# A change to a kernel

A Trainium2 kernel in raw Bass. Each change is traced through the code before it is run; then its result is given, and at the end why.

## The inputs

The reference program's inputs, by name, type and shape:

~~~text
x: float32 [6250, 256]
src: int32 [106250]
dst: int32 [106250]
L0_gnn_W1: float32 [256, 256]
L0_gnn_b1: float32 [256]
L0_gnn_W2: float32 [256, 256]
L0_gnn_b2: float32 [256]
L0_mix_W_qkv: float32 [256, 384]
L0_mix_W_out: float32 [128, 256]
L0_mix_b_out: float32 [256]
L0_ffn_W1: float32 [256, 1024]
L0_ffn_b1: float32 [1024]
L0_ffn_Wg: float32 [1024, 8]
L0_ffn_bg: float32 [8]
L0_ffn_Wd: float32 [8, 1024, 256]
L0_ffn_bd: float32 [8, 256]
L1_gnn_W_self: float32 [256, 256]
L1_gnn_W_neigh: float32 [256, 256]
L1_gnn_b: float32 [256]
L1_mix_w_qkv: float32 [256, 768]
L1_mix_b_qkv: float32 [768]
L1_mix_norm_g: float32 [256]
L1_mix_norm_b: float32 [256]
L1_mix_w_fc1: float32 [256, 768]
L1_mix_b_fc1: float32 [768]
L1_mix_w_fc2: float32 [768, 256]
L1_mix_b_fc2: float32 [256]
L1_ffn_sW1: float32 [256, 256]
L1_ffn_sb1: float32 [256]
L1_ffn_sW2: float32 [256, 128]
L1_ffn_sb2: float32 [128]
L1_ffn_sW3: float32 [128, 256]
L1_ffn_sb3: float32 [256]
L1_ffn_eW1: float32 [4, 256, 128]
L1_ffn_eb1: float32 [4, 128]
L1_ffn_eW2: float32 [4, 128, 64]
L1_ffn_eb2: float32 [4, 64]
L1_ffn_eW3: float32 [4, 64, 256]
L1_ffn_eb3: float32 [4, 256]
L1_ffn_gW: float32 [256, 4]
L1_ffn_gb: float32 [4]
~~~

## The kernel

This version passes the check below. Parts that the changes do not touch are left out, as marked.

~~~python
import itertools
from contextlib import ExitStack
import concourse.bass as bass
from concourse import mybir
F32 = mybir.dt.float32
BF16 = mybir.dt.bfloat16
I32 = mybir.dt.int32
ALU = mybir.AluOpType
ACT = mybir.ActivationFunctionType
AX = mybir.AxisListType
P = 128
N = 6250
D = 256
E = 106250
T = -(-N // P)
# ... lines 16 to 20 left out
RING = 16
# ... lines 22 to 24 left out
NE = 8
HC = HID // P
REG = (T + 1) * P
JUNK = NE * REG
ZERO = JUNK + P
# ... lines 30 to 35 left out
    def __init__(self, eng, sem, per=0):
        self.eng, self.sem, self.per, self.base, self.k = eng, sem, per, 0, 0
# ... lines 38 to 45 left out
class Step:
    def __init__(self, sem, depth=2):
        self.sem, self.depth = sem, depth
    def after(self, t):
        return self.sem, t + 1 + self.depth
    def room(self, t):
        return self.sem, t + 1
# ... lines 53 to 66 left out
def build(nc, A, out):
    with ExitStack() as ctx:
# ... lines 69 to 71 left out
        def sem(name, keep=False):
            s = nc.alloc_semaphore(name=name)
            if not keep:
                stage_sems.append(s)
            return s
# ... lines 77 to 82 left out
        XN = sb("XN", [P, T * D])
        AR = sb("AR", [P, T * D + T * (D + 1)])
        ACC = AR[:, 0:T * D]
# ... lines 86 to 90 left out
        work = sb("work", [P, 2048])
# ... lines 92 to 97 left out
        ident = sb("ident", [P, P])
# ... lines 99 to 105 left out
        dinv = sb("dinv", [P, T])
# ... lines 107 to 113 left out
        ps = [ctx.enter_context(nc.psum_tensor(f"ps{b}", [P, 512], F32)) for b in range(8)]
# ... lines 115 to 138 left out
        def stats_of(v, x, s_chain):
            def part(t, b):
                v.bn_stats(mv[:, bass.ds(t, 1), :].rearrange("p t c -> p (t c)"), x[:, bass.ds(t * D, D)]).then_inc(s_chain, 1)
# ... lines 142 to 190 left out
        g0 = wreg[:, 1024:1536].rearrange("p (c n) -> p c n", c=2)
# ... lines 192 to 200 left out
        LG = [0, 4, 12, 24, 36, T]
        KG = [0, 12, 24, 36, 44, T - 1]
        XC = [(q, min(q + 4, T)) for q in range(0, T, 4)]
        XA = 4
# ... lines 205 to 219 left out
        def steps(prefix, names):
            return [Step(sem(prefix + n)) for n in names.split()]
        def col(t):
            return bass.ds(t * D, D)
        def to_table(sp, n, h, s_tab):
            with sp.Fori(0, T) as i:
                sp.wait_ge(*h.after(i))
                sp.dma_start(table[n][bass.ds(i * P, P), :], ACC[:, bass.ds(i * D, D)]).then_inc(s_tab, 16)
            sp.wait_ge(s_tab, T * 16)
        with nc.Block() as block:
            s_x = [sem(f"x_in{q}") for q in range(5)]
            s_es, s_ed, s_sp, s_dp, s_cst, s_iota = (sem(n) for n in ("src_in", "dst_in", "src_pad", "dst_pad", "consts", "iotas"))
            s_oh, s_hs, s_pf, s_ci, s_cn, s_lb, s_sh = (sem(n) for n in "one_hot hist prefix chunk counted lower shifted".split())
            s_cg = [sem(f"chunk_row{b}") for b in range(CG)]
            s_vr = [sem(f"visit_rows{k}") for k in range(VC)]
            s_ds, s_tot, s_cv, s_vf, s_vt = (sem(n) for n in ("ds", "tot", "cv", "vf", "vt"))
            s_key, s_srt = sem("sort_key"), sem("sorted")
            s_at, s_ad, s_v0, s_lnf, s_ve, s_sl = (sem(n) for n in ("at", "ad", "v0", "lnf", "ve", "sl"))
            s_ln, s_tp, s_xt, s_mm, s_kc, s_hc = (sem("a_" + n) for n in "ln tp xt mm kc hc".split())
            s_w, s_wc, s_sa, s_sd, s_tab = (sem("a_" + n) for n in "w wc scaled_a scaled_v tab".split())
            s_km, s_p, s_sub, s_ex, s_dv = (sem("c_" + n) for n in "km p sub ex dinv".split())
            @block.sync
            def _(sp):
# ... lines 243 to 251 left out
                def x_group(q):
                    t0, t1 = LG[q], min(LG[q + 1], T - 1)
                    sp.dma_start(xv[:, t0:t1, :], A["x"][t0 * P:t1 * P, :].rearrange("(t p) d -> p t d", p=P)).then_inc(s_x[q], 16)
# ... lines 255 to 271 left out
                def to_table0(t):
# ... lines 273 to 276 left out
                    sp.dma_start(table[0][t * P:(t + 1) * P, :], ACC[:, t * D:(t + 1) * D]).then_inc(s_tab, 16)
# ... lines 278 to 290 left out
            def _(g):
                g.memset(e_i[:, 1, KC - 1, :], PAD_DST).then_inc(s_cst, 1)
                g.memset(e_i[:, 0, KC - 1, :], 0).then_inc(s_cst, 1)
                g.memset(XN[:, (T - 1) * D:T * D], 0.0).then_inc(s_cst, 1)
# ... lines 295 to 302 left out
                g.memset(ident[:, :], 0.0).then_inc(s_cst, 1)
# ... lines 304 to 316 left out
                for t in range(T):
                    if t >= CG:
                        g.wait_ge(s_cn, t - CG + 1)
                    g.indirect_dma_start(out=cgat[t % CG], out_offset=None, in_=dst_pad,
                                         in_offset=bass.IndirectOffsetOnAxis(ap=cidx[:, t:t + 1].bitcast(I32), axis=0)).then_inc(s_cg[t % CG], 16)
# ... lines 322 to 329 left out
            def _(a):
# ... lines 331 to 334 left out
                def h_copy(t):
                    a.wait_ge(s_kc, t + 1)
                    a.copy(ACC[:, t * D:(t + 1) * D], ps[5 + t % 3][:, 0:D]).then_inc(s_hc, 1)
                def scale(ts):
                    for t in ts:
# ... lines 340 to 342 left out
                        a.activation(h, h, ACT.Copy, scale=dinv[:, t:t + 1]).then_inc(s_sa, 1)
# ... lines 344 to 347 left out
                for t in range(T + 3):
                    if t + 3 < T:
                        ln(t + 3)
                    if t < T:
# ... lines 352 to 354 left out
                        a.copy(xT[t % 3], ps[t % 2][:, 0:D]).then_inc(s_xt, 1)
# ... lines 356 to 360 left out
                for j in range(XA):
                    t0, t1 = XC[j]
                    a.wait_ge(s_sub, j + 1)
                    a.activation(Kt[:, t0:t1, :], Kt[:, t0:t1, :], ACT.Exp).then_inc(s_ex, 1)
            @block.tensor
            def _(pe):
# ... lines 367 to 375 left out
                def search(t):
# ... lines 377 to 383 left out
                    if t == 43:
                        pe.wait_ge(s_key, 1)
                        for q, rep in enumerate((key, cnt0, first0, iota[:, 0:T])):
                            pe.transpose(ps[3][0:T, q * P:(q + 1) * P], rep, ident[:, :]).then_inc(s_srt, 1)
# ... lines 388 to 411 left out
                for c in range(2):
                    ins = pe.transpose(ps[3][:, c * P:(c + 1) * P], wq[:, c, :], ident[:, :])
# ... lines 414 to 416 left out
                pe.transpose(ps[1][:, 0:P], kmax, ident[:, :]).then_inc(s_p, 1)
                pe.wait_ge(s_km, 2)
                pe.matmul(ps[1][:, P:2 * P], nmat, ident[:, :], start=True, stop=True).then_inc(s_p, 1)
                def visit_list(k):
# ... lines 421 to 423 left out
                    for a in range(2):
                        pe.transpose(ps[(0, 2)[k % 2]][:, a * P:a * P + P], vst[:, (2 * (k % 2) + a) * P:(2 * (k % 2) + a + 1) * P],
                                     ident[:, :]).then_inc(s_vt, 1)
                pe.wait_ge(s_hc, T)
                for k in range(VC):
                    if 1 <= k <= XA:
                        pe.wait_ge(s_ex, k)
                        for t in range(*XC[k - 1]):
# ... lines 432 to 434 left out
            def _(v):
# ... lines 436 to 463 left out
                def stats(t):
                    if t in LG:
                        v.wait_ge(s_x[LG.index(t)], 32 if t == LG[4] else 16)
                    v.bn_stats(mv[:, t, :], XN[:, t * D:(t + 1) * D]).then_inc(s_sl, 1)
# ... lines 468 to 480 left out
                def search(t):
# ... lines 482 to 523 left out
                    if t == 43:
                        t49 = gsml[:, T:2 * T]
                        link(v.tensor_scalar(t49, deg[:, :], 1.0, None, ALU.add))
                        rsqrt(v, link, t49, dinv[:, :], gsml[:, 0:T], T)
# ... lines 528 to 551 left out
                for t in range(T + 2):
# ... lines 553 to 557 left out
                    for g, t0, t1 in ((2, 2, 8), (3, 12, 18), (4, 23, 30)):
                        if t0 <= t < t1:
                            for u in range(LG[g] + 2 * (t - t0), min(LG[g] + 2 * (t - t0) + 2, LG[g + 1])):
                                stats(u)
                        if t == t1:
# ... lines 563 to 576 left out
                for t0, t1 in XC[0:XA + 1]:
                    v.tensor_tensor(Kt[:, t0:t1, :], Kt[:, t0:t1, :], kmax.unsqueeze(1).broadcast_to([P, t1 - t0, P]), ALU.add).then_inc(s_sub, 1)
# ... lines 579 to 586 left out
                for k in range(VC):
                    for t in left[3 * k:3 * k + 3]:
                        h = ACC[:, t * D:(t + 1) * D]
                        v.tensor_scalar(h, h, dinv[:, t:t + 1], None, ALU.mult).then_inc(s_sd, 1)
# ... lines 591 to 593 left out
                    at = 2 * (k % 2) * P
                    v.tensor_copy(vst[:, at:at + P], e_i[:, 0, k, :]).then_inc(s_vf, 1)
                    v.tensor_scalar(vst[:, at + P:at + 2 * P], e_i[:, 1, k, :], tv[:, k:k + 1], None, ALU.add).then_inc(s_vf, 1)
# ... lines 597 to 603 left out
        def turns(first, last, side, visit):
            for i in range(first, last):
                x0, x1 = bound(i), bound(i + 1)
                for q in range(max(x1 - x0, QN)):
                    if q < QN:
                        side(i, q)
                    if x0 + q < x1:
                        visit(x0 + q)
                side(i, QN)
        def has(t):
            return 0 <= t < T
        b_row, b_row2 = bias_rows[:, 0:D], bias_rows[:, D:2 * D]
        LAG = 11
        MSLOTS = ((0, 2, 4, 6, 7, 8), (9, 11, 13, 15, 16, 17))
        xr = [free(4096 + b * D, D) for b in range(3)]
        FOLD_DVE = [(9, 1), (9, 6), (9, 11), (9, 16), (10, 4)]
        FOLD_PE = [(9, 4), (9, 9), (9, 14), (10, 2)]
        def x1_of(t):
            return free(t % 16 * D, D)
        def mixed(i):
            if LAG <= i <= 2 * LAG - 2:
                return [2 * (i - LAG), 2 * (i - LAG) + 1]
            return [i - 1] if 2 * LAG - 1 <= i <= T else []
        def mix_steps(i, q, k):
            return [m for n, m in enumerate(mixed(i)) if MSLOTS[n][k] == q]
        r_row, r_xT = work[:, 0:D], work[:, 2 * D:3 * D]
        b_z = gates[:, 512:768]
        b_x1, b_xT = work[:, D:2 * D], work[:, 3 * D:4 * D]
        hot = [mring[:, :], gates[:, 0:4 * P], work[:, 1024:1536], work[:, 1536:2048]]
        s_gr = [sem(f"b_g{u}") for u in range(RING // 2)]
        s_mv, s_av, s_abs, s_hot = (sem("b_" + n) for n in "visit added abs hot".split())
        row, tp, xt, gm, rb, r, bz, bx1, bw, btp, bxt, bmm, bh = (
            Step(sem("b_" + n), 1) for n in "row tp xt gm rb r z x1 w btp bxt mm h".split())
# ... lines 637 to 643 stand in the diff
            @block.sync
            def _(sp):
                load_bias(sp, b_row, A["L0_gnn_b1"], s_bias)
                load_bias(sp, b_row2, A["L0_mix_b_out"], s_bias)
                def x_tile(s):
                    if s == T - 1:
                        sp.dma_start(xr[s % 3][0:LAST], A["x"][(T - 1) * P:N, :]).then_inc(s_x[s % 3], 16)
                    else:
                        t = loads(mybir.EngineType.SP, slot[0:1, s:s + 1], T - 2)[0]
                        sp.dma_start(xr[s % 3], A["x"][bass.ds(t * P, P), :]).then_inc(s_x[s % 3], 16)
                x_tile(0)
                x_tile(1)
                for s in range(T):
                    if s + 2 < T:
                        if s > 0:
                            sp.wait_ge(*bw.after(s - 1))
                        x_tile(s + 2)
                    sp.wait_ge(*bh.after(s))
                    t = loads(mybir.EngineType.SP, slot[0:1, s:s + 1], T - 1)[0]
                    sp.dma_start(table[1][bass.ds(t * P, P), :], ACC[:, bass.ds(t * D, D)]).then_inc(s_tab, 16)
                sp.wait_ge(s_tab, T * 16)
            @block.gpsimd
# ... lines 666 to 673 stand in the diff
            def _(a):
# ... lines 675 to 681 stand in the diff
                    ins.then_inc(s_abs, 1)
                    a.wait_ge(s_abs, Q + 1)
                    a.activation(hot[Q % 4], hot[Q % 4], ACT.Relu, scale=-1.0, bias=one[:, :]).then_inc(s_hot, 1)
                def visit(x):
                    if x % 4 == 3 and x // 4 + 3 < VIS // 4:
                        one_hot(x // 4 + 3)
                def side(i, q):
                    s, j = i - 1, XA + i
                    if q == 1 and j < len(XC):
                        if i > 0:
                            a.wait_ge(s_ks, i)
                        a.activation(Kt[:, XC[j][0]:XC[j][1], :], Kt[:, XC[j][0]:XC[j][1], :], ACT.Exp).then_inc(s_ke, 1)
                    for m in mix_steps(i, q, 0):
                        t = loads(mybir.EngineType.Activation, slot[0:1, m:m + 1], T - 1)[0]
                        a.wait_ge(*tp.room(m))
                        a.copy(r_row, XN[:, bass.ds(t * D, D)]).then_inc(row.sem, 1)
                    for m in mix_steps(i, q, 2):
                        a.wait_ge(*tp.after(m))
                        a.wait_ge(*gm.room(m))
                        a.copy(r_xT, ps[4][:, 0:D]).then_inc(xt.sem, 1)
                    if q == 9 and has(s):
                        a.wait_ge(*btp.after(s))
                        a.wait_ge(*bmm.room(s))
                        a.copy(b_xT, ps[7][:, 0:D]).then_inc(bxt.sem, 1)
                for Q in range(3):
                    one_hot(Q)
                turns(0, T + 1, side, visit)
            @block.tensor
            def _(pe):
                start(pe, tp, gm, btp, bmm)
                def visit(x):
# ... lines 713 to 725 stand in the diff
                        pe.wait_ge(s_kv, 1)
                        for c in range(2):
                            ins = pe.transpose(ps[4][:, c * P:(c + 1) * P], pxn[:, c * P:(c + 1) * P], ident[:, :])
                    if n == 1:
                        pe.wait_ge(s_kv, 2)
                        for c in range(2):
                            ins = pe.matmul(ps[6][:, 0:P], wv[:, c, :], pxT[:, c, :], start=c == 0, stop=c == 1)
                    if n == 2:
                        pe.wait_ge(s_kv, 3)
                        ins = pe.matmul(ps[4][:, 0:D], cT, wout, start=True, stop=True)
                    if n == 3:
                        pe.wait_ge(s_kv, 4)
                        for c in range(2):
                            ins = pe.matmul(ps[6][:, c * D:(c + 1) * D], wqT[:, c * P:(c + 1) * P], m1, start=True, stop=True)
                    ins.then_inc(s_kp, 1)
                def side(i, q):
                    s, j = i - 1, XA + i
                    if q in (6, 12) and j < len(XC):
                        pe.wait_ge(s_ke, i + 1)
                        t0, t1 = XC[j]
                        for t in range(t0 if q == 6 else t0 + 2, min(t1, t0 + 2) if q == 6 else t1):
                            ins = context(pe, t)
                            if t == T - 1:
                                ins.then_inc(s_kp, 1)
                    if (i, q) in FOLD_PE:
                        fold(FOLD_PE.index((i, q)))
                    for m in mix_steps(i, q, 1):
                        pe.wait_ge(*row.after(m))
                        pe.wait_ge(*r.room(m))
                        pe.transpose(ps[4][:, 0:P], r_row[:, 0:P], ident[:, :])
                        pe.transpose(ps[4][:, P:D], r_row[:, P:D], ident[:, :]).then_inc(tp.sem, 1)
                    if q == 5 and has(s):
                        pe.wait_ge(*bx1.after(s))
                        pe.wait_ge(*bh.room(s))
                        pe.transpose(ps[7][:, 0:P], b_x1[:, 0:P], ident[:, :])
                        pe.transpose(ps[7][:, P:D], b_x1[:, P:D], ident[:, :]).then_inc(btp.sem, 1)
                    for m in mix_steps(i, q, 3):
                        pe.wait_ge(*xt.after(m))
                        pe.wait_ge(s_kv, 5)
                        for c in range(2):
                            ins = pe.matmul(ps[4][:, D:2 * D], r_xT[:, c * P:(c + 1) * P], g0[:, c, :], start=c == 0, stop=c == 1)
                        ins.then_inc(gm.sem, 1)
                    if q == 13 and has(s):
                        pe.wait_ge(*bxt.after(s))
                        for c in range(2):
                            ins = pe.matmul(ps[7][:, D:2 * D], b_xT[:, c * P:(c + 1) * P], w2[:, c, :], start=c == 0, stop=c == 1)
                        ins.then_inc(bmm.sem, 1)
                turns(0, T + 1, side, visit)
            @block.vector
            def _(v):
                start(v, rb, r, bz, bx1, bw, bh)
                held = {}
# ... lines 778 to 786 stand in the diff
                            v.tensor_tensor(acc, acc, pair(y), ALU.add).then_inc(s_av, 1)
                def tile_of(t):
                    return loads(mybir.EngineType.DVE, slot[0:1, t:t + 1], T - 1)[0]
                link = Chain(v, s_kl)
                def fold(n):
                    v.wait_ge(s_kp, n + 1)
                    if n == 0:
                        link(v.reciprocal(nmax, ps[6][:, 0:1]))
                        link(v.tensor_scalar(pxn, ps[4][:, 0:D], nmax, 32.0 ** -0.5, ALU.mult, ALU.mult))
# ... lines 796 to 801 left out
                    if n == 3:
                        link(v.tensor_copy(m1, ps[4][:, 0:D]))
                    if n == 4:
                        link(v.tensor_copy(wreg[:, 1024:1536], ps[6][:, :]))
                    v.sem_inc(s_kv, 1)
                def side(i, q):
                    s = i - 1
                    if q == 10 and XA + i + 1 < len(XC):
                        t0, t1 = XC[XA + i + 1]
                        v.tensor_tensor(Kt[:, t0:t1, :], Kt[:, t0:t1, :], kmax.unsqueeze(1).broadcast_to([P, t1 - t0, P]), ALU.add).then_inc(s_ks, 1)
                    if (i, q) in FOLD_DVE:
                        fold(FOLD_DVE.index((i, q)))
                    if q == 1 and has(s):
                        held["s"] = tile_of(s)
                        v.wait_ge(s_bias, 2 * 16)
                        v.wait_ge(s_av, bound(s + 1) if s < T - 1 else VIS)
                        v.wait_ge(*bx1.after(s - 1))
                        v.scalar_tensor_tensor(b_z, ACC[:, bass.ds(held["s"] * D, D)], dinv[:, bass.ds(held["s"], 1)], b_row, ALU.mult,
                                               ALU.add).then_inc(bz.sem, 1)
                    if q == 2 and has(s):
                        v.wait_ge(*bz.after(s))
                        v.wait_ge(*btp.room(s))
                        v.wait_ge(*bw.room(s))
                        v.scalar_tensor_tensor(b_x1, b_z, 0.0, XN[:, bass.ds(held["s"] * D, D)], ALU.max, ALU.add).then_inc(bx1.sem, 1)
                    if q == 6 and has(s):
                        v.wait_ge(*bx1.after(s))
                        v.wait_ge(s_x[s % 3], 16 * (s // 3 + 1))
                        if s >= 16:
                            v.wait_ge(*r.after(s - 16))
                        v.tensor_tensor(x1_of(s), b_x1, xr[s % 3], ALU.add).then_inc(bw.sem, 1)
                    for m in mix_steps(i, q, 4):
                        v.wait_ge(*bw.after(m))
                        v.tensor_tensor(x1_of(m), x1_of(m), b_row2, ALU.add).then_inc(rb.sem, 1)
                    for m in mix_steps(i, q, 5):
                        at = XN[:, bass.ds(tile_of(m) * D, D)]
                        v.wait_ge(*gm.after(m))
                        v.wait_ge(*rb.after(m))
                        v.tensor_tensor(at, x1_of(m), ps[4][:, D:2 * D], ALU.add).then_inc(r.sem, 1)
                    if q == 17 and has(s):
                        v.wait_ge(*bmm.after(s))
                        v.tensor_scalar(ACC[:, bass.ds(held["s"] * D, D)], ps[7][:, D:2 * D], dinv[:, bass.ds(held["s"], 1)], None,
                                        ALU.mult).then_inc(bh.sem, 1)
                turns(0, T + 1, side, visit)
        ff1 = wreg[:, 0:2048].rearrange("p (c n) -> p c n", c=2)
        b1row = wreg[:, 2048:2048 + HID]
        wg = wreg[:, 3072:3072 + HC * NE].rearrange("p (k n) -> p k n", n=NE)
        bgr, i8 = wreg[:, 3136:3144], wreg[:, 3144:3152]
        ltri = wreg[:, 3152:3152 + P]
        ones = wreg[:, 3280:3280 + P]
        valid, junk_row = wreg[:, 3408:3408 + T], wreg[:, 3457:3457 + T]
        cnt = wreg[:, 3506:3514]
        pcol = wreg[:, 3514:3515]
        HR0 = 20736
        hr = [AR[:, HR0 + b * HID:HR0 + (b + 1) * HID] for b in range(3)]
        hT = AR[:, HR0 + 3 * HID:HR0 + 4 * HID]
        bdtab = AR[:, HR0:HR0 + NE * D]
        XW0 = 16384
        XW = [AR[:, XW0 + b * HC * D:XW0 + (b + 1) * HC * D] for b in range(2)]
        XH, XHT = AR[:, 12544:12544 + HID], AR[:, 13568:13568 + HID]
        xy = AR[:, 14592:14592 + D]
        xbd = [AR[:, 14848 + b * D:14848 + (b + 1) * D] for b in range(2)]
        xoff, xexp = work[0:1, 1840:1840 + NB1].bitcast(I32), work[0:1, 1880:1880 + NB1].bitcast(I32)
        dq, av8, xkey, xsel = (work[:, 1920 + 8 * q:1928 + 8 * q] for q in range(4))
        avm, xkm = (work[:, 1952 + q:1953 + q] for q in range(2))
        xall = work[:, 1960:1960 + BLK]
# ... lines 867 to 869 left out
        def wd_of(e):
            return AR[:, e * HC * D:(e + 1) * HC * D] if e < WDN else XW[e - WDN]
        def has_block(k):
            return 0 <= k < NB1
        f_row, f_xT, zbuf = work[:, 0:D], work[:, D:2 * D], work[:, 1536:1536 + D]
        hot = [mring[:, :], work[:, 512:1024], work[:, 1024:1536]]
        banks = [0, 1, 2, 5]
        l8, key8, sel8, rnk8 = (work[:, 1792 + 8 * q:1800 + 8 * q] for q in range(4))
        m1x, km, posv = (work[:, 1824 + q:1825 + q] for q in range(3))
# ... lines 879 to 905 left out
        s_gr = [sem(f"f_g{u}") for u in range(RING // 2)]
        s_mv, s_av, s_abs, s_hot = (sem("f_" + n) for n in "visit added abs hot".split())
        srow, ftp, fxt, ffm, fhb, fgl, ft8, fht, flg, fsl, fpf, fps = (
            Step(sem("f_" + n), 1) for n in "srow tp xt mm hb gl t8 ht lg sl pf pos".split())
        s_w, s_k, s_kc, s_ns, s_sl, s_ps = (sem("f_" + n) for n in "w k kc norm route place".split())
# ... lines 911 to 913 left out
        xt8, xcp, xmm, xyb = (Step(sem("x_" + n), 1) for n in "t8 cp mm yb".split())
        s_pk, s_xh, s_xy, s_ti, s_zr, s_z = (sem("x_" + n) for n in "pick rows y_out tail_i zero_row zeros".split())
        s_xw = [sem(f"x_wd{b}") for b in range(2)]
        s_tz = sem("x_tail_zero")
        with nc.Block() as block:
            @block.sync
            def _(sp):
# ... lines 921 to 930 left out
                for i in range(T + 4):
                    k = i - 12
                    if has_block(k):
                        sp.wait_ge(s_pk, NPICK * (k + 1))
                        at = sp.value_load(xoff[0:1, k:k + 1], min_val=0, max_val=JUNK - P)
# ... lines 936 to 939 left out
                        sp.dma_start(XH, h_sorted[bass.ds(at, P), :]).then_inc(s_xh, 16)
                        sp.wait_ge(xmm.sem, k)
                        sp.dma_start(XW[k % 2].rearrange("p (k n) -> p k n", n=D),
                                     A["L0_ffn_Wd"][bass.ds(e, 1)].rearrange("e (k p) n -> p (e k) n", p=P)).then_inc(s_xw[k % 2], 16)
                        sp.wait_ge(xyb.sem, k)
                        sp.dma_start(xbd[k % 2], A["L0_ffn_bd"][bass.ds(e, 1)].rearrange("e n -> (e n)").partition_broadcast(P)
# ... lines 946 to 963 left out
            def _(g):
# ... lines 965 to 975 left out
                def visit(x):
                    u = x % RING
                    if x >= RING and x % 2 == 0:
                        g.wait_ge(s_mv, (x + 2 - RING) // 2)
                    g.indirect_dma_start(out=rows[:, u * D:(u + 1) * D], out_offset=None, in_=table[1],
                                         in_offset=bass.IndirectOffsetOnAxis(ap=src_idx[:, x:x + 1], axis=0)).then_inc(s_gr[u // 2], 16)
                def side(i, q):
                    f = i - 6
                    if q == 6 and has(f):
                        g.wait_ge(*fps.after(f))
                        g.wait_ge(*fgl.after(f))
                        g.indirect_dma_start(out=h_sorted, out_offset=bass.IndirectOffsetOnAxis(ap=idx_stage[:, f % 3:f % 3 + 1], axis=0),
                                             in_=hr[f % 3], in_offset=None).then_inc(s_sc[f % 3], 16)
                    if q == 17 and i == T:
                        g.wait_ge(s_mv, VIS // 2)
                        g.memset(zrow, 0.0).then_inc(s_zr, 1)
                turns(0, T + 6, side, visit)
                g.wait_ge(s_ti, 1)
                g.wait_ge(s_zr, 1)
                for e in range(NE):
                    g.indirect_dma_start(out=h_sorted, out_offset=bass.IndirectOffsetOnAxis(ap=tail_i[:, e:e + 1], axis=0),
# ... lines 997 to 1001 left out
            def _(a):
                start(a, fgl, fht)
                def one_hot(Q):
                    if Q >= 3:
                        a.wait_ge(s_mv, 2 * Q - 4)
                    for k in range(4):
                        ins = a.activation(hot[Q % 3][:, k * P:(k + 1) * P], iota[:, :], ACT.Abs, scale=-1.0,
                                           bias=dst_rel[:, 4 * Q + k:4 * Q + k + 1])
                    ins.then_inc(s_abs, 1)
                    a.wait_ge(s_abs, Q + 1)
                    a.activation(hot[Q % 3], hot[Q % 3], ACT.Relu, scale=-1.0, bias=one[:, :]).then_inc(s_hot, 1)
                def visit(x):
                    if x % 4 == 3 and x // 4 + 2 < VIS // 4:
                        one_hot(x // 4 + 2)
                def side(i, q):
                    f, k = i - 3, i - 13
                    if q == 11 and has_block(k):
                        a.wait_ge(*xt8.after(k))
                        a.wait_ge(*xmm.room(k))
                        a.copy(XHT[:, 0:512], ps[3][:, :])
                        a.copy(XHT[:, 512:1024], ps[4][:, :]).then_inc(xcp.sem, 1)
# ... lines 1023 to 1025 left out
                    if q == 16 and has(f):
                        a.wait_ge(*ft8.after(f))
                        a.wait_ge(*flg.room(f))
                        a.copy(hT[:, 0:512], ps[3][:, :])
                        a.copy(hT[:, 512:1024], ps[4][:, :]).then_inc(fht.sem, 1)
# ... lines 1031 to 1033 left out
                turns(0, T + 5, side, visit)
            @block.tensor
            def _(pe):
                start(pe, ftp, ffm, ft8, flg, fpf, xt8, xmm)
                pe.wait_ge(s_k, 8)
                def visit(x):
                    Q = x // 4
                    if x % 4 == 0:
                        pe.wait_ge(s_hot, Q + 1)
                    if x % 2 == 0:
                        if x >= 2 * len(banks):
                            pe.wait_ge(s_av, x + 2 - 2 * len(banks))
                        pe.wait_ge(s_gr[x % RING // 2], x // RING * 32 + 32)
                    ins = pe.matmul(pair(x), hot[Q % 3][:, x % 4 * P:(x % 4 + 1) * P],
                                    rows[:, x % RING * D:(x % RING + 1) * D], start=True, stop=True)
                    if x % 2 == 1:
                        ins.then_inc(s_mv, 1)
                def side(i, q):
                    s, f, b = i - 2, i - 3, i - 13
                    if q in (9, 10) and has_block(b):
# ... lines 1054 to 1059 left out
                        for k in range(4 * (q - 9), 4 * (q - 8)):
                            ins = pe.transpose(ps[3 + k // 4][:, k % 4 * P:(k % 4 + 1) * P], XH[:, k * P:(k + 1) * P], ident[:, :])
# ... lines 1062 to 1093 left out
                    if q == 8 and has(s):
# ... lines 1095 to 1097 left out
                        pe.transpose(ps[7][:, D + P:2 * D], f_row[:, P:D], ident[:, :]).then_inc(ftp.sem, 1)
# ... lines 1099 to 1113 left out
            def _(v):
                start(v, srow, fxt, fhb, fsl, fps, xyb)
                link = Chain(v, s_kc)
                held = {}
# ... lines 1118 to 1125 left out
                def visit(x):
                    if x % RING == 0:
                        held["cols"] = loads(mybir.EngineType.DVE, acc_at[0:1, x:x + RING], (T - 1) * D)
                    if x % 2 == 1:
                        v.wait_ge(s_mv, x // 2 + 1)
                        for y in (x - 1, x):
                            acc = ACC[:, bass.ds(held["cols"][y % RING], D)]
                            if y > 0:
                                v.wait_ge(s_av, y)
                            v.tensor_tensor(acc, acc, pair(y), ALU.add).then_inc(s_av, 1)
                def tile_of(t):
                    return loads(mybir.EngineType.DVE, slot[0:1, t:t + 1], T - 1)[0]
                def residual(s, k):
                    if k > 0 or s > 0:
                        v.wait_ge(s_ns, NS * s + k)
                    if k == 0:
# ... lines 1142 to 1144 left out
                        v.wait_ge(s_av, bound(s + 1) if s < T - 1 else VIS)
                        v.scalar_tensor_tensor(zbuf, ACC[:, bass.ds(t * D, D)], dinv[:, bass.ds(t, 1)], b_row, ALU.mult,
                                               ALU.add).then_inc(s_ns, 1)
                    elif k == 1:
                        v.scalar_tensor_tensor(held["x"], zbuf, 0.0, held["x"], ALU.max, ALU.add).then_inc(s_ns, 1)
                    elif k < NORM + 2:
                        norm(v, k - 2, held["x"], n_stats, n_w).then_inc(s_ns, 1)
                    else:
                        v.wait_ge(*ftp.room(s))
                        v.tensor_scalar(f_row, held["x"], n_w[:, 0:1], n_w[:, 3:4], ALU.subtract, ALU.mult).then_inc(s_ns, 1)
# ... lines 1155 to 1176 left out
                def place(f, k):
# ... lines 1178 to 1190 left out
                    if k == 4:
                        v.tensor_copy(pos_all[:, bass.ds(tile_of(f), 1)], idx_stage[:, f % 3:f % 3 + 1]).then_inc(s_ps, 1)
# ... lines 1193 to 1213 left out
                def side(i, q):
# ... lines 1215 to 1262 left out
        with nc.Block() as block:
            s_v, s_a, s_bp, s_bt, s_bd = (sem("e_" + n) for n in "v a bp table bd".split())
            mxg, sm = gsml[:, 0:T], gsml[:, T:2 * T]
            c1, c2, ex, y = steps("e_", "c1 c2 ex y")
            t8 = Step(sem("e_t8"), 4)
# ... lines 1268 to 1270 left out
            def _(sp):
                load_bias(sp, bdtab, A["L0_ffn_bd"].rearrange("e n -> (e n)"), s_bd)
                sp.wait_ge(s_bt, 1)
                for t in range(NB2 + 3):
                    if t < NB2:
                        at = sp.value_load(hoff[0:1, t:t + 1], min_val=0, max_val=ZERO)
                        sp.wait_ge(*t8.room(t))
                        sp.dma_start(hL[t % 4], h_sorted[bass.ds(at, P), :]).then_inc(s_hl[t % 4], 16)
# ... lines 1279 to 1285 left out
            def _(a):
# ... lines 1287 to 1289 left out
                for t in range(NB2):
# ... lines 1291 to 1293 left out
                    a.copy(bT[b][:, 512:1024], ps[2 * b + 1][:, :]).then_inc(c2.sem, 1)
            @block.tensor
            def _(pe):
                start(pe, t8, ex)
                pe.wait_ge(s_bp, 1)
                for q in range(3):
                    pe.transpose(ps[7][0:1, q * P:(q + 1) * P], bcol[4 + q], ident[:, :]).then_inc(s_bp, 1)
# ... lines 1301 to 1303 left out
                def p_ex(t):
                    at = pe.value_load(eoff[0:1, t:t + 1], min_val=0, max_val=XW0 + HC * D)
# ... lines 1306 to 1323 left out
            def _(v):
# ... lines 1325 to 1376 left out
                def v_y(t):
                    at = v.value_load(doff[0:1, t:t + 1], min_val=0, max_val=(NE - 1) * D)
# ... lines 1379 to 1381 left out
                    v.tensor_tensor(yb[t % 2], ps[4 + t % 2][:, 0:D], bdtab[:, bass.ds(at, D)], ALU.add).then_inc(y.sem, 1)
# ... lines 1383 to 1428 left out
        with nc.Block() as block:
            xt, mm, tb = steps("h_", "xt mm tb")
            row, gr, tp = (Step(sem("h_" + n), 4) for n in "row gr tp".split())
            ya = Step(sem("h_ya"), YG)
            s_yg = [sem(f"h_yg{b}") for b in range(YG)]
            s_w, s_sl, s_n, s_nf, s_one, s_tab, s_bs, s_k = (sem("h_" + n) for n in "w sl n nf one tab bs k".split())
# ... lines 1435 to 1465 left out
            def _(g):
# ... lines 1467 to 1472 left out
                for t in range(T):
                    g.wait_ge(*ya.room(t))
                    g.indirect_dma_start(out=yg[t % YG], out_offset=None, in_=y_sorted,
                                         in_offset=bass.IndirectOffsetOnAxis(ap=pos_all[:, t:t + 1], axis=0)).then_inc(s_yg[t % YG], 16)
# ... lines 1477 to 1487 left out
            def _(a):
                start(a, row, tb)
                def a_tb(t):
                    a.wait_ge(*mm.after(t))
                    a.copy(ACC[:, t * D:(t + 1) * D], ps[2 + t % 2][:, 0:D]).then_inc(tb.sem, 1)
                for t in range(T):
                    a.wait_ge(s_nf, t // HG + 1)
                    a.wait_ge(*gr.room(t))
                    a.activation(x3[t % 4][:, 0:D], XN[:, t * D:(t + 1) * D], ACT.Identity, bias=nmr[:, t:t + 1],
                                 scale=rstd[:, t:t + 1]).then_inc(row.sem, 1)
# ... lines 1498 to 1570 left out
        t1 = ACC[:, 2048:2560].rearrange("p (c n) -> p c n", c=2)
# ... lines 1572 to 1687 left out
        s_mv, s_av, s_abs, s_hota, s_hotv = (sem("j_" + n) for n in "visit added abs hot_a hot_v".split())
        row, tp, xt, gm, w2s, mh, tn, hx, f1, f2, o = (Step(sem("j_" + n), 1) for n in "row tp xt gm w2 mh tn hx f1 f2 o".split())
        s_gl = sem("j_gl")
        srow, ftp, fxt, gt, lg, e1, pr, e2, l1a, l1, r1, l2, wg, wt, wtc, bw, mu, r2, l3, ad = (
# ... lines 1692 to 1699 left out
        with nc.Block() as block:
# ... lines 1701 to 1717 left out
            def _(a):
# ... lines 1719 to 1728 left out
                def mix_row(t):
                    at = loads(mybir.EngineType.Activation, slot[0:1, t:t + 1], T - 1)[0]
# ... lines 1731 to 1733 left out
                def side(i, q):
# ... lines 1735 to 1782 left out
                def visit(x):
# ... lines 1784 to 1789 left out
            def _(pe):
                start(pe, tp, gm, tn, f1, f2, ftp, gt, l1a, l1, l2, wt, bw, l3)
                def visit(x):
                    u, Q = x % RING, x // 4
# ... lines 1794 to 1814 left out
                def side(i, q):
# ... lines 1816 to 1890 left out
            def _(v):
# ... lines 1892 to 1894 left out
                held = {}
# ... lines 1896 to 1900 left out
                def visit(x):
# ... lines 1902 to 1986 left out
                def side(i, q):
# ... lines 1988 to 2052 left out
~~~

## The check

Each version is built for the chip and then run in the instruction-level simulator with its race detector on. The run must end, and the outputs must be finite and agree with the reference within bounds. A version can fail by a data race, a semaphore race, a deadlock, NaN or inf, wrong values, a read of memory that it has not written, or a refusal by the build. The simulator fills memory that was never written with NaN and refuses most reads of bytes that still belong to an earlier tile. The race detector takes semaphore waits and drains, with what follows from them, as order. Queue order serves between TensorE's matmuls and transposes, except in the row-tile case below; on another engine it does not order a compute instruction's write after an earlier compute instruction's read, whatever the distance. It also counts as data races, when nothing orders them, two engines on one PSUM bank and 32-partition quadrant, reads included; two matmuls from different row tiles of one tiling mode into one bank and quadrant; and two Pool instructions in which different Q7 cores both read or both write the same 16 partitions, the cores being counted from each operand's start partition. A wait on an engine's compute instruction covers its earlier compute instructions. Most reads of SBUF or PSUM bytes last written under another tensor's name are refused, padding included.

## Change 1, to the kernel above

~~~diff
--- before.py
+++ after.py
@@ -637,7 +637,7 @@
         s_bias, s_tab = sem("b_bias"), sem("b_tab")
         s_x = [sem(f"b_xin{b}") for b in range(3)]
         s_ke, s_ks, s_kp, s_kv, s_kl = (sem("b_k" + n) for n in "e s p v l".split())
-        banks = [0, 1, 2, 3, 5]
+        banks = [0, 1, 2, 3]
         def pair(x):
             return ps[banks[x // 2 % len(banks)]][:, x % 2 * D:(x % 2 + 1) * D]
         with nc.Block() as block:
@@ -666,8 +666,8 @@
             def _(g):
                 for x in range(VIS):
                     u = x % RING
-                    if x >= RING and x % 2 == 0:
-                        g.wait_ge(s_mv, (x + 2 - RING) // 2)
+                    if x >= RING and x % 4 == 0:
+                        g.wait_ge(s_mv, (x + 4 - RING) // 4)
                     g.indirect_dma_start(out=rows[:, u * D:(u + 1) * D], out_offset=None, in_=table[0],
                                          in_offset=bass.IndirectOffsetOnAxis(ap=src_idx[:, x:x + 1], axis=0)).then_inc(s_gr[u // 2], 16)
             @block.scalar
@@ -675,7 +675,7 @@
                 start(a, row, xt, bxt)
                 def one_hot(Q):
                     if Q >= 4:
-                        a.wait_ge(s_mv, 2 * Q - 6)
+                        a.wait_ge(s_mv, Q - 3)
                     for k in range(4):
                         ins = a.activation(hot[Q % 4][:, k * P:(k + 1) * P], iota[:, :], ACT.Abs, scale=-1.0,
                                            bias=dst_rel[:, 4 * Q + k:4 * Q + k + 1])
@@ -713,13 +713,13 @@
                     Q = x // 4
                     if x % 4 == 0:
                         pe.wait_ge(s_hot, Q + 1)
+                        if x >= 2 * len(banks):
+                            pe.wait_ge(s_av, x + 4 - 2 * len(banks))
                     if x % 2 == 0:
-                        if x >= 2 * len(banks):
-                            pe.wait_ge(s_av, x + 2 - 2 * len(banks))
                         pe.wait_ge(s_gr[x % RING // 2], x // RING * 32 + 32)
                     ins = pe.matmul(pair(x), hot[Q % 4][:, x % 4 * P:(x % 4 + 1) * P], rows[:, x % RING * D:(x % RING + 1) * D],
                                     start=True, stop=True)
-                    if x % 2 == 1:
+                    if x % 4 == 3:
                         ins.then_inc(s_mv, 1)
                 def fold(n):
                     if n == 0:
@@ -778,9 +778,9 @@
                 def visit(x):
                     if x % RING == 0:
                         held["cols"] = loads(mybir.EngineType.DVE, acc_at[0:1, x:x + RING], (T - 1) * D)
-                    if x % 2 == 1:
-                        v.wait_ge(s_mv, x // 2 + 1)
-                        for y in (x - 1, x):
+                    if x % 4 == 3:
+                        v.wait_ge(s_mv, x // 4 + 1)
+                        for y in range(x - 3, x + 1):
                             acc = ACC[:, bass.ds(held["cols"][y % RING], D)]
                             if y > 0:
                                 v.wait_ge(s_av, y)
~~~

### Trace

1. The diff, hunk by hunk.
 - `banks` goes from five PSUM banks (0, 1, 2, 3, 5) to four (0, 1, 2, 3), so `pair(x)` has 8 half-bank places.
 - Pool: the ring wait on `s_mv` moves to every fourth visit, with value `(x + 4 - RING) // 4`.
 - Scalar: `one_hot(Q)` waits for `s_mv >= Q - 3` before it rewrites `hot[Q % 4]`.
 - Tensor: the `s_av` wait moves under `x % 4 == 0` with value `x - 4`, and the increment of `s_mv` comes at `x % 4 == 3`.
 - Vector: `visit` waits and adds only at `x % 4 == 3`: it waits `x // 4 + 1`, and adds four visits to `ACC`, each add raising `s_av` by 1.

2. PSUM places. `ps[banks[x // 2 % len(banks)]]` puts visits 0 to 3 in banks 0 and 1, 4 to 7 in banks 2 and 3, and 8 to 11 in banks 0 and 1 again. At x = 8 the tensor queue waits for `s_av >= 8 + 4 - 8 = 4`, so adds 0 to 3 are complete. At x = 12 it waits for 8, which covers 4 to 7. A middle trip, x = 400, waits for 396, which covers 392 to 395, the previous holders of its two banks. Could a vector read then meet a matmul in one bank and quadrant? The vector reads group x // 4 after its `s_mv` value, when all four matmuls are complete, and the next group writes the other two banks. The Trainium skill asks for PSUM to be guarded by bank and quadrant; these waits do that.

3. Bank 5 is no longer used by visits. The side work printed in this block uses `ps[4]`, `ps[6]` and `ps[7]`, so banks 0 to 3 do not meet it in the printed lines. `context(pe, t)` is left out, but the set of visit banks only shrank, so no new overlap arises there.

4. Semaphore counts. Matmuls of visits 0 to 3 raise `s_mv` to 1, and 4 to 7 to 2.
 - Pool, x = 16: `(16 + 4 - 16) // 4` = 1, so visits 0 to 3 have read row slots 0 to 3, and gathers 16 to 19 rewrite exactly those. At x = 20 the value is 2, which covers slots 4 to 7.
 - Scalar, Q = 4: `Q - 3` = 1, so the matmuls that read `hot[0]` are complete. Q = 5 waits for 2, covering visits 4 to 7 and `hot[1]`.
 - Vector, x = 3: waits for 1; x = 7 waits for 2.
 Every printed use of `s_mv` in this block has been rescaled. The later `g.wait_ge(s_mv, VIS // 2)` belongs to a block that makes its own `s_mv` from `"f_"` names.

5. Gather semaphores. The tensor still waits at each even x for `x // RING * 32 + 32` on `s_gr[x % RING // 2]`, two gathers of 16. Could a gather of the next round raise that semaphore early? Gather 16 comes only after matmul 3, which follows the wait at x = 0 and x = 2 on the tensor queue. That closes it.

6. The vector add chain. `if y > 0: v.wait_ge(s_av, y)` makes add y follow add y - 1. At x = 3 the waits are 1, 2, 3 and the count ends at 4. `held["cols"]` is reloaded at `x % RING == 0`; since RING = 16 is a multiple of 4, a group never straddles two loads.

7. Other readers of `s_av`. The unchanged vector `side` has, at `q == 1 and has(s)` with s = i - 1: `v.wait_ge(s_av, bound(s + 1) if s < T - 1 else VIS)`. Only the vector engine raises `s_av`, through its own `visit`. Is the awaited count always reached by instructions earlier in that queue? In `turns`, turn i has x0 = `bound(i)`, and per q it calls `side(i, q)` first and then `visit(x0 + q)`. So before `side(i, 1)` the visits called run through x0, and the wait asks for s_av >= `bound(i)` = x0.

8. Before the change, adds queued after `visit(x0)` were 2 * ((x0 + 1) // 2): x0 for even x0 and x0 + 1 for odd, always enough. This explains why the wait sits at q = 1 and not q = 0. After the change the count is 4 * ((x0 + 1) // 4):
 - x0 = 16: 16, enough.
 - x0 = 19: 20, enough.
 - x0 = 17: 16, one short.
 - x0 = 18: 16, two short.
 So a bound that leaves 1 or 2 modulo 4 makes the vector queue wait for adds that stand behind that wait in its own queue.

9. What values does `bound` take? Its definition is left out. What is printed: E / 128 rounds up to 831 chunks, T = 49, and side slots run from 0 to 17, so a tile takes about 18 visits. 831 + 49 = 880 is an estimate of VIS, about 17.96 per tile. A bound that follows this is 17 or 18 at i = 1, both in the failing classes. Steps of 18 would give 18, 36, 54, so i = 1 would fail and i = 2 would not. Only a bound kept to residues 0 and 3 modulo 4 for every turn would escape, and no printed line shows such rounding. The unconditional `max(x1 - x0, QN)` does not settle it either way.

10. Consequence for i = 1 with bound 18. Visits 0 to 18 are called, groups at x = 3, 7, 11, 15 are added, and `s_av` stands at 16. The wait for 18 stays closed, because adds 16 and 17 come at `visit(19)`, after `side(1, 1)` and `side(1, 2)`. The tensor queue finishes group 16 to 19, then group 20 to 23 with its wait for 16, and stops at x = 24, which waits for 20, or sooner at `bx1.after(0)`. The scalar and Pool queues stop behind `s_mv`. Nothing else raises `s_av`.

11. The last turn. For s = T - 1 the wait is for VIS at i = T, q = 1. A VIS of 880 divides by 4, so the final group is complete if the last visits fall before that point. VIS itself is defined in unseen lines.

12. Weighing. The rescaled ring, bank and one-hot counts hold, and no data race was found. The fault to expect is the vector engine waiting on its own later adds at the first turn whose bound is 1 or 2 modulo 4, probably turn 1. It would hold on every schedule, since it lies within a single queue. The only reservation is the unseen `bound`. The forecast is a deadlock.

Verdict before the run: it deadlocks (chance of passing: 7 in 100).

### Result

The version deadlocked.

~~~text
DeadlockException: Deadlock detected!
simulate(): machine quiescent with 5 timeline(s) still parked — deadlock:
  Core 0: DVE waits for an instruction of its own.
  The program has branches, so an instruction said to be still to come may never run.
  Core 0: DVE is stuck at I-11760 (EventSemaphore, just before kernel.py:819): b_added (Sem111) is 36 and must be >= 37. DVE I-11780 (TensorTensor, kernel.py:787) would add 1, but comes 8 instructions after this wait, on the same engine; 843 more instructions would add to it.
  Core 0: PL is stuck at I-3733 (RegisterMove, just before kernel.py:671): b_visit (Sem110) is 10 and must be >= 11. PE I-8927 (Matmult, kernel.py:720) would add 1, but comes 8 instructions after I-8917, where PE is stuck; 209 more instructions would add to it.
  Core 0: SP is stuck at I-2250 (TensorLoad, kernel.py:127): b_h (Sem126) is 2 and must be >= 3. DVE I-11916 (TensorScalarPtr, kernel.py:842) would add 1, but comes 46 instructions after I-11760, where DVE is stuck; 47 more instructions would add to it.
  Core 0: PE is stuck at I-8917 (EventSemaphore, just before kernel.py:760): b_x1 (Sem121) is 2 and must be >= 3. DVE I-11775 (TensorScalarPtr, kernel.py:825) would add 1, but comes 5 instructions after I-11760, where DVE is stuck; 47 more instructions would add to it.
  Core 0: ACT is stuck at I-6517 (EventSemaphore, just before kernel.py:705): b_btp (Sem123) is 2 and must be >= 3. PE I-8919 (Matmult, kernel.py:761) would add 1, but comes 2 instructions after I-8917, where PE is stuck; 47 more instructions would add to it.
~~~

## Trying a fix

Step 8 found this. DVE's line gives `b_added` 36 against 37, with its next add 8 instructions later; `b_x1` at 2 marks s = 2, so it is turn 3, not turn 1. The wait must follow `visit(x0 + 2)`: slot 3, with its dependent at 4, before PE's slot 5.

~~~diff
--- before.py
+++ after.py
@@ -812,5 +812,5 @@
                     if (i, q) in FOLD_DVE:
                         fold(FOLD_DVE.index((i, q)))
-                    if q == 1 and has(s):
+                    if q == 3 and has(s):
                         held["s"] = tile_of(s)
                         v.wait_ge(s_bias, 2 * 16)
@@ -819,5 +819,5 @@
                         v.scalar_tensor_tensor(b_z, ACC[:, bass.ds(held["s"] * D, D)], dinv[:, bass.ds(held["s"], 1)], b_row, ALU.mult,
                                                ALU.add).then_inc(bz.sem, 1)
-                    if q == 2 and has(s):
+                    if q == 4 and has(s):
                         v.wait_ge(*bz.after(s))
                         v.wait_ge(*btp.room(s))
~~~

Before slot 3 the calls run through `visit(x0 + 2)`, so every residue of the bound has its adds queued. `bx1` at slot 4 still precedes the tensor's slot 5 and the vector's slot 6, and needs no later matmul. The waits and their values stay. The risk is an unseen `bound` giving a turn fewer than three visits with an unfinished group, or a second fault that the deadlock hid; both look small. Chance of passing: 88 in 100.

The patched version passed the check.

The run confirms that two slots' delay lets every turn pass in the simulator; the patched version was not run on a chip. It cures the fault: batching and awaited counts stay, and only the two vector steps move later in the turn. The cause's "s = 2, so it is turn 3" is false: PE awaits `bx1.after(s)`, s + 2 = 3, so s = 1 in turn 2. `bound` is left out, so the printed lines do not show whether a turn can have fewer than three visits.

## Why change 1 failed

Only the vector queue raises `s_av`, so each wait on it there needs its adds queued ahead. Before the change, groups of two gave 2 * ((x0 + 1) // 2), never below x0, at slot 1. At slot 3, 4 * ((x0 + 3) // 4) is never below x0 either, where the turn has three visits. A chip would hang too (not run): the Trainium skill makes VectorE's queue strict FIFO and names unsatisfiable waits as a hang cause.

The trace in hindsight. Step 8 decided it: "one short" at a bound that leaves 1 modulo 4. Steps 9 and 12 guessed the turn from the left-out `bound`: "17 or 18 at i = 1" and "probably turn 1" are false, as turn 1 passed, and turn 2 has bound 37, not the 36 of step 9's steps of 18. The 2 in `b_x1` counts one starting credit: 2 + 1 + 47 is 50 for 49 tiles.

In step 10, under its own bound of 18, "then group 20 to 23" is wrong: `side(1, 5)` stops the tensor queue at `bx1` after visit 22; the hedge "or sooner" half covers it. Two more points of step 10 are wrong. `visit(19)` comes after `side(1, 1)` but before `side(1, 2)`. The scalar queue stops at its `btp` wait in `side(1, 9)`, not behind `s_mv`, as the message shows for ACT in turn 2.

The doubt over VIS closes: 36 + 1 + 843 = 880. Steps 2 to 5 stay supported by the printed code, and the patched version passes with their waits unchanged.

To carry over. When work on an in-order queue is batched more coarsely, recount, at each wait in that same queue on a semaphore that only this queue raises, how many increments are queued ahead of it, for every remainder of the batch size that can occur.
